# A change to a kernel

A Trainium2 kernel in Tile for eight cores. Each change is traced through the code before it is run; then its result is given, and at the end why.

## The inputs

From the reference program:

~~~python
kernel_name = 'mk_xattn_seq_d2_seqx_r2_c9be3d'
~~~

The reference program's inputs, by name, type and shape, before any split over the cores:

~~~text
x: bfloat16 [8, 100, 512]
ctx_1024: bfloat16 [8, 722, 512]
L0_xattn_wq: bfloat16 [512, 512]
L0_xattn_bq: bfloat16 [512]
L0_xattn_wk: bfloat16 [512, 512]
L0_xattn_bk: bfloat16 [512]
L0_xattn_wv: bfloat16 [512, 512]
L0_xattn_bv: bfloat16 [512]
L0_xattn_wo: bfloat16 [512, 512]
L0_xattn_bo: bfloat16 [512]
L0_xattn_ln1_g: bfloat16 [512]
L0_xattn_ln1_b: bfloat16 [512]
L0_xattn_ln2_g: bfloat16 [512]
L0_xattn_ln2_b: bfloat16 [512]
L0_xattn_w1: bfloat16 [512, 2048]
L0_xattn_b1: bfloat16 [2048]
L0_xattn_w2: bfloat16 [2048, 512]
L0_xattn_b2: bfloat16 [512]
L1_xattn_Wq: bfloat16 [512, 1024]
L1_xattn_Wk: bfloat16 [512, 1024]
L1_xattn_Wv: bfloat16 [512, 1024]
L1_xattn_Wfc: bfloat16 [1024, 512]
L1_xattn_gamma: bfloat16 [512]
L1_xattn_beta: bfloat16 [512]
~~~

## The kernel

This version passes the check below.

~~~python
from concourse import mybir
from concourse.libnrt import PhysicalAddress, get_dma_mask_from_physical, logical_to_physical_core_id
BF = mybir.dt.bfloat16
F32 = mybir.dt.float32
ACT = mybir.ActivationFunctionType
OP = mybir.AluOpType
AX = mybir.AxisListType
ENG = mybir.EngineType
SQ, SK, E = 100, 722, 512
SKP = 768
KT = 6
KN = [128] * 5 + [82]
TABLE = "natural_log_exp_and_others"
def input_shard_spec():
    b = ("core_a", "core_b", "hbm")
    return {"x": (b, None, None), "ctx_1024": (b, None, None)}
def kernel(tc, ins, outs):
    nc = tc.nc
    from contextlib import ExitStack
    from itertools import chain
    with ExitStack() as es:
        cst = es.enter_context(tc.sbuf_pool(name="cst", bufs=1))
        wk_ = es.enter_context(tc.sbuf_pool(name="work", bufs=3))
        pools = {}
        def psum(wide, narrow):
            if pools:
                pools["stack"].close()
            st = pools["stack"] = es.enter_context(ExitStack())
            pools["p1"] = st.enter_context(tc.psum_pool(name=f"p{wide}{len(names)}", bufs=wide, reuse_waits="tile"))
            pools["s"] = st.enter_context(tc.psum_pool(name=f"s{wide}{len(names)}", bufs=narrow, reuse_waits="tile"))
            names.append(wide)
        names = []
        es.enter_context(tc.manual_schedule(engines={ENG.PE, ENG.Activation, ENG.DVE, ENG.SP}))
        psum(2, 4)
        def T(shape, dt, name):
            return cst.tile(shape, dt, name=name)
        def P1T():
            return pools["p1"].tile([128, 2, 512], F32, name="p1")
        def S(shape=(128, 512), dt=F32):
            return pools["s"].tile(list(shape), dt, name="s")
        craw = T([128, KT, E], BF, "craw")
        xs = T([128, E], BF, "xs")
        ctx = ins["ctx_1024"]
        nc.sync.dma_start(out=craw[:, 0, :], in_=ctx[0, 0:128, :])
        nc.scalar.dma_start(out=craw[:, 1, :], in_=ctx[0, 128:256, :])
        nc.scalar.dma_start(out=craw[:, 2, :], in_=ctx[0, 256:384, :])
        nc.scalar.dma_start(out=craw[:, 3:5, :], in_=ctx[0, 384:640, :].rearrange("(t p) d -> p t d", p=128))
        def wtile(key, kt, n):
            return T([128, kt, n], BF, "w_" + key), ins[key][:, :].rearrange("(k p) n -> p k n", p=128)
        wk, wk_d = wtile("L0_xattn_wk", 4, 512)
        wq, wq_d = wtile("L0_xattn_wq", 4, 512)
        wv, wv_d = wtile("L0_xattn_wv", 4, 512)
        wo, wo_d = wtile("L0_xattn_wo", 4, 512)
        w1, w1_d = wtile("L0_xattn_w1", 4, 2048)
        w2, w2_d = wtile("L0_xattn_w2", 16, 512)
        Wk = [T([128, 4, 512], BF, f"Wk{i}") for i in range(2)]
        Wk_d = ins["L1_xattn_Wk"][:, :].rearrange("(k p) n -> p k n", p=128)
        Wq, Wq_d = wtile("L1_xattn_Wq", 4, 1024)
        Wv, Wv_d = wtile("L1_xattn_Wv", 4, 1024)
        Wf, Wf_d = wtile("L1_xattn_Wfc", 8, 512)
        for i in range(2):
            nc.sync.dma_start(out=Wv[:, 2 * i : 2 * i + 2, 0:512], in_=Wv_d[:, 2 * i : 2 * i + 2, 0:512])
        nc.sync.dma_start(out=craw[:82, 5, :], in_=ctx[0, 640:722, :])
        nc.sync.dma_start(out=xs[:SQ, :], in_=ins["x"][0, :, :])
        nc.sync.dma_start(out=Wk[0][:], in_=Wk_d[:, :, 0:512])
        nc.sync.dma_start(out=wk[:], in_=wk_d)
        nc.sync.dma_start(out=wq[:], in_=wq_d)
        nc.sync.dma_start(out=wv[:], in_=wv_d)
        nc.sync.dma_start(out=Wk[1][:], in_=Wk_d[:, :, 512:1024])
        nc.sync.dma_start(out=Wv[:, :, 512:1024], in_=Wv_d[:, :, 512:1024])
        nc.sync.dma_start(out=wo[:], in_=wo_d)
        for i in range(4):
            nc.sync.dma_start(out=w1[:, :, 512 * i : 512 * i + 512], in_=w1_d[:, :, 512 * i : 512 * i + 512])
        prmA = T([8, 128], BF, "prmA")
        prmC = T([12, 128], BF, "prmC")
        prmB = T([24, 128], BF, "prmB")
        for i, nme in enumerate(["ln1_g", "ln1_b"]):
            nc.scalar.dma_start(out=prmA[4 * i : 4 * i + 4, :], in_=ins["L0_xattn_" + nme][:].rearrange("(a b) -> a b", b=128))
        nc.scalar.preload_act_table_set(TABLE)
        ident = T([128, 128], BF, "ident")
        nc.gpsimd.memset(ident[:], 0.0)
        nc.gpsimd.affine_select(
            out=ident[:], in_=ident[:], compare_op=OP.not_equal, fill=1.0, base=0, pattern=[[-1, 128]], channel_multiplier=1
        )
        ones = T([1, 128], BF, "ones")
        nc.gpsimd.memset(ones[:], 1.0)
        eps_t = {}
        for e in (1e-5, 1e-6):
            t = T([128, 1], F32, "eps%d" % len(eps_t))
            nc.gpsimd.memset(t[:], e)
            eps_t[e] = t
        mv = T([128, KT + 1, 2], F32, "mv")
        nc.gpsimd.memset(mv[:], 1.0)
        for i, nme in enumerate(["bk", "bq", "bv"]):
            nc.gpsimd.dma_start(out=prmC[4 * i : 4 * i + 4, :], in_=ins["L0_xattn_" + nme][:].rearrange("(a b) -> a b", b=128))
        def bload(key):
            t = T([128, E], BF, "b_" + key)
            nc.gpsimd.dma_start(out=t[:], in_=ins[key][:].partition_broadcast(128))
            return t
        for i, (nme, r0, nr) in enumerate([("ln2_g", 0, 4), ("ln2_b", 4, 4), ("b1", 8, 16)]):
            nc.gpsimd.dma_start(out=prmB[r0 : r0 + nr, :], in_=ins["L0_xattn_" + nme][:].rearrange("(a b) -> a b", b=128))
        K0T = T([128, 4, SKP], BF, "K0T")
        QP = 112
        Q0T = T([128, 4, QP], BF, "Q0T")
        V0 = T([128, KT, 16, 33], BF, "V0")
        K1T = T([128, 8, SKP], BF, "K1T")
        V1 = T([128, KT, 16, 65], BF, "V1")
        Q1T = T([128, 8, SQ], BF, "Q1T")
        nc.gpsimd.memset(Q0T[:, :, SQ:QP], 0.0)
        nc.gpsimd.memset(K1T[:, :, SK:SKP], 0.0)
        nc.gpsimd.memset(V0[:, :, :, 32:33], 1.0)
        nc.gpsimd.memset(V1[:, :, :, 64:65], 1.0)
        sel1 = T([128, 128], BF, "sel1")
        nc.gpsimd.memset(sel1[:], 0.0)
        for r in range(2):
            nc.gpsimd.memset(sel1[64 * r : 64 * r + 1, :], 1.0)
        NM = 4
        ms = []
        for i in range(NM):
            m = T([128, 128], BF, f"m{i}")
            nc.gpsimd.memset(m[:], 0.0)
            ms.append(m)
        NP = 4
        pTs = []
        for i in range(NP):
            p = T([128, 2, KT, 128], BF, f"pT{i}")
            nc.gpsimd.memset(p[:, :, :, SQ:128], 0.0)
            pTs.append(p)
        xps = []
        for i in range(3):
            t = T([QP, 2, SKP], BF, f"xp{i}")
            nc.gpsimd.memset(t[:, :, SK:SKP], 0.0)
            xps.append(t)
        rows = T([1, 2, E], BF, "rows")
        nc.gpsimd.dma_start(out=rows[:, 0, :], in_=ins["L0_xattn_bo"][:].unsqueeze(0))
        b2B = bload("L0_xattn_b2")
        gaB = bload("L1_xattn_gamma")
        beB = bload("L1_xattn_beta")
        def rstd_of(out, var, eps):
            nc.scalar.activation(out, var, ACT.Ln, bias=eps_t[eps][: var.shape[0], :])
            nc.scalar.activation(out, out, ACT.Exp, scale=-0.5)
        every = T([128, 8, E], BF, "every")
        nc.gpsimd.memset(every[:SQ], 0.0)
        st = T([128, KT + 1, 6], F32, "st")
        rs = T([128, KT + 1, 1], F32, "rs")
        cn = T([128, KT, E], BF, "cn")
        xn = T([128, E], BF, "xn")
        cT = T([128, 4, SK], BF, "cT")
        nT = T([128, 4, SK], BF, "nT")
        def ln_stats(i, src, n):
            nc.vector.bn_stats(st[:n, i, :], src)
            nc.vector.bn_aggr(mv[:n, i, :], st[:n, i, :])
        def ln_apply(i, dst, src, n):
            nc.vector.tensor_scalar(dst, src, mv[:n, i, 0:1], rs[:n, i, :], OP.subtract, OP.mult)
        HK = [(0, 384), (384, 338)]
        def raw_tr(t):
            n = KN[t]
            ps = S((128, 4, 128), BF)
            for d in range(4):
                nc.tensor.transpose(ps[:, d, :n], craw[:n, t, d * 128 : (d + 1) * 128], ident[:n, :n])
            (nc.vector.tensor_copy if t < 2 else nc.scalar.copy)(cT[:, :, t * 128 : t * 128 + n], ps[:, :, :n])
        def ln_tr(hf, d, eng):
            k0, kw = HK[hf]
            ps = S((128, 384), BF)
            for t in range(3 * hf, 3 * hf + 3):
                n = KN[t]
                nc.tensor.transpose(
                    ps[:, t * 128 - k0 : t * 128 - k0 + n], cn[:n, t, d * 128 : (d + 1) * 128], ident[:n, :n]
                )
            if eng == 0:
                nc.vector.tensor_scalar(nT[:, d, k0 : k0 + kw], ps[:, :kw], G1[:, d : d + 1], B1[:, d : d + 1], OP.mult, OP.add)
            else:
                nc.scalar.activation(
                    nT[:, d, k0 : k0 + kw], ps[:, :kw], ACT.Identity, bias=B1[:, d : d + 1], scale=G1[:, d : d + 1]
                )
        def transp4(dst, src, scale=None, bias=None):
            ps = S((128, 4, 128), BF)
            for d in range(4):
                nc.tensor.transpose(ps[:, d, :SQ], src[:SQ, d * 128 : (d + 1) * 128], ident[:SQ, :SQ])
            if scale is None:
                nc.vector.tensor_copy(dst[:], ps[:, :, :SQ])
            else:
                for d in range(4):
                    nc.vector.tensor_scalar(
                        dst[:, d, :], ps[:, d, :SQ], scale[:, d : d + 1], bias[:, d : d + 1], OP.mult, OP.add
                    )
        def kproj(ps, j, w, src, hf):
            for d in range(4):
                yield nc.tensor.matmul(
                    ps, w[:, d, j * 128 : (j + 1) * 128], src[:, d, hf * 361 : hf * 361 + 361], start=d == 0, stop=d == 3
                )
        def vproj(ps, t, w, src, c0):
            for d in range(4):
                yield nc.tensor.matmul(
                    ps, src[:, d, t * 128 : t * 128 + KN[t]], w[:, d, c0 : c0 + 512], start=d == 0, stop=d == 3
                )
        def run(g):
            for _ in g:
                pass
        def k1_full(j):
            ps = P1T()
            for hf in range(2):
                run(kproj(ps[:, hf, :361], j % 4, Wk[j // 4], cT, hf))
            nc.scalar.copy(K1T[:, j, 0:SK].rearrange("p (h k) -> p h k", h=2), ps[:, :, :361])
        def bank(wide):
            if wide is None:
                return S()
            return P1T()[:, 0, :] if wide is True else wide
        onv = [False]
        def evac(dst, src):
            (nc.vector.tensor_copy if onv[0] else nc.scalar.copy)(dst, src)
        def k1_half(j, hf, wide=None):
            ps = bank(wide)
            yield from kproj(ps[:, :361], j % 4, Wk[j // 4], cT, hf)
            evac(K1T[:, j, hf * 361 : hf * 361 + 361], ps[:, :361])
        def k0_half(j, hf, wide=None):
            ps = bank(wide)
            yield from kproj(ps[:, :361], j, wk, nT, hf)
            if onv[0]:
                nc.vector.tensor_scalar(
                    K0T[:, j, hf * 361 : hf * 361 + 361], ps[:, :361], BK[:, j : j + 1], None, OP.add
                )
            else:
                nc.scalar.activation(
                    K0T[:, j, hf * 361 : hf * 361 + 361], ps[:, :361], ACT.Identity, bias=BK[:, j : j + 1]
                )
        def v1_half(t, hf, wide=None):
            n = KN[t]
            ps = bank(wide)
            yield from vproj(ps[:n, :], t, Wv, cT, hf * 512)
            evac(V1[:n, t, hf * 8 : hf * 8 + 8, 0:64], ps[:n, :].rearrange("p (h e) -> p h e", e=64))
        def v0_one(t, _, wide=None):
            n = KN[t]
            ps = bank(wide)
            yield from vproj(ps[:n, :], t, wv, nT, 0)
            evac(V0[:n, t, :, 0:32], ps[:n, :].rearrange("p (h e) -> p h e", e=32))
        def q_proj(dst, w, src, g, bias, n=4):
            ps = S((128, 4, 128), F32)
            for j in range(n):
                for d in range(4):
                    nc.tensor.matmul(
                        ps[:, j, :SQ], w[:, d, (g + j) * 128 : (g + j + 1) * 128], src[:, d, :], start=d == 0, stop=d == 3
                    )
            if bias is None:
                nc.scalar.copy(dst[:, g : g + n, :], ps[:, :n, :SQ])
            else:
                nc.vector.scalar_tensor_tensor(
                    dst[:, g : g + 4, :SQ],
                    ps[:, :, :SQ],
                    SC0,
                    bias.unsqueeze(2).to_broadcast([128, 4, SQ]),
                    OP.mult,
                    OP.add,
                )
        fill = []
        def unit(wide=None):
            f, a, b = fill.pop(0)
            return f(a, b, wide)
        def filler(k=1, on=False):
            onv[0] = on
            for _ in range(k):
                if fill:
                    run(unit())
            onv[0] = False
        warm = T([128, 512], BF, "warm")
        nc.vector.memset(warm[:], 0.0)
        wps = S()
        for i in range(5):
            nc.tensor.matmul(wps[:], warm[:, 0:128], warm[:])
        raw_tr(0)
        raw_tr(1)
        for t in range(5):
            ln_stats(t, craw[:, t, :], 128)
        run(v1_half(0, 0))
        raw_tr(2)
        run(v1_half(1, 0))
        raw_tr(3)
        raw_tr(4)
        run(v1_half(2, 0))
        raw_tr(5)
        rstd_of(rs[:, 0:3, 0], mv[:, 0:3, 1], 1e-5)
        run(v1_half(3, 0))
        ln_stats(5, craw[:82, 5, :], 82)
        ln_stats(6, xs[:SQ, :], SQ)
        for t in range(3):
            ln_apply(t, cn[:, t, :], craw[:, t, :], 128)
        pA_ps = S((128, 8), BF)
        nc.tensor.transpose(pA_ps[:, :8], prmA[:8, :], ident[:8, :8])
        PA = T([128, 8], F32, "PA")
        nc.vector.tensor_copy(PA[:], pA_ps[:, :8])
        G1, B1 = PA[:, 0:4], PA[:, 4:8]
        rstd_of(rs[:, 3:7, 0], mv[:, 3:7, 1], 1e-5)
        for t in range(3, 6):
            ln_apply(t, cn[: KN[t], t, :], craw[: KN[t], t, :], KN[t])
        ln_apply(6, xn[:SQ, :], xs[:SQ, :], SQ)
        run(v1_half(4, 0))
        for d in range(4):
            ln_tr(0, d, d % 2)
        run(v1_half(5, 0))
        k1_full(0)
        for d in range(4):
            ln_tr(1, d, d % 2)
        pC_ps = S((128, 12), BF)
        nc.tensor.transpose(pC_ps[:, :12], prmC[:12, :], ident[:12, :12])
        PC = T([128, 12], F32, "PC")
        nc.vector.tensor_copy(PC[:], pC_ps[:, :12])
        BK, BQ, BV = [PC[:, 4 * i : 4 * i + 4] for i in range(3)]
        SC0 = 1.0 / 32**0.5
        nc.vector.tensor_scalar(BQ, BQ, SC0, None, OP.mult)
        xnT = T([128, 4, SQ], BF, "xnT")
        transp4(xnT, xn, G1, B1)
        k1_full(1)
        run(k0_half(0, 0))
        run(k0_half(0, 1))
        q_proj(Q0T, wq, xnT, 0, BQ)
        run(k1_half(2, 0))
        OT0 = T([128, 4, SQ], BF, "OT0")
        neg1 = T([128, 2], F32, "neg1")
        nc.gpsimd.memset(neg1[:], -1.0)
        class Attn:
            def __init__(self, L):
                self.L = L
                self.QT, self.KT_, self.V, self.OT = (Q0T, K0T, V0, OT0) if L == 0 else (Q1T, K1T, V1, None)
                self.dh = 32 if L == 0 else 64
                self.R = 4 if L == 0 else 2
                self.sel = None if L == 0 else sel1
                self.scale = 1.0 / 32**0.5 if L == 0 else 1.0 / 8.0
                self.copy = nc.scalar.copy if L else nc.vector.tensor_copy
                self.mT = {}
                self.oq = None
                self.ready = None
                self.OTs = {}
                self.done = []
                self.n = 0
            def loc(self, p, k):
                h = 2 * p + k
                return h // self.R, (h % self.R) * self.dh
            def p1(self, p, k):
                j, a = self.loc(p, k)
                m = ms[p % NM]
                tl = P1T()
                for hf in range(2):
                    yield nc.tensor.matmul(
                        tl[:SQ, hf, :361],
                        self.QT[a : a + self.dh, j, :],
                        self.KT_[a : a + self.dh, j, hf * 361 : hf * 361 + 361],
                    )
                nc.vector.tensor_reduce(m[:SQ, a : a + 1], tl[:SQ, :, :361], AX.XY, OP.max, negate=True)
            def mt(self, p, ps):
                m = ms[p % NM]
                nc.tensor.transpose(ps[:, :SQ], m[:SQ, :], ident[:SQ, :SQ])
            def mt_copy(self, p, ps):
                mT = wk_.tile([128, SQ], BF, name="mT")
                self.copy(mT[:], ps[:, :SQ])
                self.mT[p] = mT
            def mtfin(self, p, upto=8, copy=None):
                ps = S((128, 3, 128), BF)
                mo = cst.tile([128, 3, SQ], BF, name=f"mo{self.n}")
                self.n += 1
                lo = hi = 1
                if p is not None:
                    nc.tensor.transpose(ps[:, 0, :SQ], ms[p % NM][:SQ, :], ident[:SQ, :SQ])
                    self.mT[p] = mo[:, 0, :]
                    lo = 0
                for j, oq in [x for x in self.done if x[0] <= upto]:
                    nc.tensor.transpose(ps[:, hi, :SQ], oq[:SQ].rearrange("p h e -> p (h e)"), ident[:SQ, :SQ])
                    self.OTs[j] = mo[:, hi, :]
                    hi += 1
                self.done = [x for x in self.done if x[0] > upto]
                (copy or self.copy)(mo[:, lo:hi, :], ps[:, lo:hi, :SQ])
            def p2(self, p, k, h, s=None):
                j, a = self.loc(p, k)
                dh = self.dh
                k0, k1 = ((0, 3, 6) if k and not self.L else (0, 2, 6))[h : h + 2]
                n = k1 - k0
                if s is None:
                    s = S()
                for i in range(n):
                    kt = k0 + i
                    yield nc.tensor.matmul(
                        s[:, i * SQ : (i + 1) * SQ],
                        self.KT_[a : a + dh, j, kt * 128 : kt * 128 + 128],
                        self.QT[a : a + dh, j, :],
                        start=i == 0,
                        stop=False,
                    )
                yield nc.tensor.matmul(
                    s[:, : n * SQ],
                    self.sel[a : a + dh, :],
                    self.mT[p][a : a + dh, :].unsqueeze(1).to_broadcast([dh, n, SQ]),
                    start=False,
                    stop=True,
                )
                nc.scalar.activation(
                    pTs[p % NP][:, k, k0:k1, :SQ],
                    s[:, : n * SQ].rearrange("p (k q) -> p k q", q=SQ),
                    ACT.Exp,
                    scale=self.scale,
                )
            def av(self, p):
                dh = self.dh
                w = dh + 1
                bank = S()
                o = bank[:, : 2 * w].rearrange("p (k e) -> p k e", k=2)
                ready, self.ready = self.ready, None
                if ready:
                    ft = bank[:, 256:320].bitcast(BF)
                    self.fin_tr(ready, ft)
                for k in (1, 0):
                    h = 2 * p + k
                    for kt in range(KT):
                        n = KN[kt]
                        nc.tensor.matmul(
                            o[:, k, :], pTs[p % NP][:n, k, kt, :], self.V[:n, kt, h, :], start=kt == 0, stop=kt == KT - 1
                        )
                ri = wk_.tile([128, 2], F32, name="ri")
                if self.L and p < 5:
                    os = wk_.tile([128, 2, w], F32, name="os")
                    nc.scalar.copy(os[:SQ], o[:SQ])
                    oq = T([128, 2, dh], BF, f"oqd{p}")
                    nc.gpsimd.tensor_tensor(ri[:SQ, :], os[:SQ, :, dh], neg1[:SQ, :], OP.pow)
                    nc.gpsimd.tensor_tensor(
                        oq[:SQ], os[:SQ, :, 0:dh], ri[:SQ, :].unsqueeze(2).to_broadcast([SQ, 2, dh]), OP.mult
                    )
                    self.done.append((p, oq))
                    return
                if self.L:
                    nc.vector.reciprocal(ri[:SQ, :], o[:SQ, :, dh])
                    oq = T([128, 2, dh], BF, f"oqd{p}")
                    nc.vector.tensor_tensor(
                        oq[:SQ], o[:SQ, :, 0:dh], ri[:SQ, :].unsqueeze(2).to_broadcast([SQ, 2, dh]), OP.mult
                    )
                    self.done.append((p, oq))
                    return
                nc.vector.reciprocal(ri[:SQ, :], o[:SQ, :, dh])
                if p % 2 == 0:
                    self.oq = wk_.tile([128, 4, dh], BF, name="oq0")
                c = 2 * (p % 2)
                nc.vector.tensor_tensor(
                    self.oq[:SQ, c : c + 2, :],
                    o[:SQ, :, 0:dh],
                    ri[:SQ, :].unsqueeze(2).to_broadcast([SQ, 2, dh]),
                    OP.mult,
                )
                if p % 2:
                    self.ready = (p // 2, self.oq)
                if ready:
                    self.fin_copy(ready, ft)
            def fin_tr(self, ready, ps):
                nc.tensor.transpose(ps[:, :SQ], ready[1][:SQ].rearrange("p h e -> p (h e)"), ident[:SQ, :SQ])
            def fin_copy(self, ready, ps):
                j = ready[0]
                nc.vector.tensor_scalar(self.OT[:, j, :], ps[:, :SQ], BV[:, j : j + 1], None, OP.add)
            def fin(self):
                ready, self.ready = self.ready, None
                ps = S((128, 128), BF)
                self.fin_tr(ready, ps)
                self.fin_copy(ready, ps)
        def inter(*gens):
            gens = [g for g in gens if g is not None]
            while gens:
                for g in list(gens):
                    try:
                        next(g)
                    except StopIteration:
                        gens.remove(g)
        def step(*gens, n=1):
            for _ in range(n):
                for g in gens:
                    next(g, None)
        fill += [(k0_half, 1, 0), (k0_half, 1, 1)] + [(v0_one, t, 0) for t in range(KT)]
        fill += [(k0_half, j, hf) for j in (2, 3) for hf in range(2)]
        fill += [(k1_half, 2, 1)] + [(k1_half, j, hf) for j in range(3, 8) for hf in range(2)]
        fill += [(v1_half, t, 1) for t in range(KT)]
        A = Attn(0)
        mx = [T([128, 2], F32, f"mx{i}") for i in range(4)]
        psum(3, 2)
        def scores(b):
            tl = [P1T(), P1T()]
            for hf in range(2):
                for k in range(2):
                    j, a = A.loc(b, k)
                    nc.tensor.matmul(
                        tl[k][:QP, hf, :361],
                        Q0T[a : a + 32, j, :],
                        K0T[a : a + 32, j, hf * 361 : hf * 361 + 361],
                    )
            for k in range(2):
                nc.vector.tensor_reduce(mx[b % 4][:QP, k : k + 1], tl[k][:QP, :, :361], AX.XY, OP.max, negate=True)
            return tl
        def expo(b, k, tl):
            nc.scalar.activation(
                xps[b % 3][:, k, 0:SK].rearrange("p (h c) -> p h c", h=2),
                tl[k][:QP, :, :361],
                ACT.Exp,
                bias=mx[b % 4][:QP, k : k + 1],
            )
        def transpose(b, k0, k1):
            nc.sync.dma_start_transpose(
                out=pTs[b % NP][:, k0:k1].rearrange("p h k q -> p (h k) q")[:, :, :QP],
                in_=xps[b % 3][:, k0:k1, :].rearrange("p h k -> p (h k)"),
            )
        def fin():
            if A.ready:
                A.fin()
        for b in range(8):
            d = b - 3
            tl = scores(b)
            filler(1)
            expo(b, 0, tl)
            if b == 7:
                transpose(b, 0, 1)
            if d >= 0:
                A.av(d)
            else:
                filler(1, True)
            expo(b, 1, tl)
            transpose(b, 1 if b == 7 else 0, 2)
            nc.sync.dma_start(out=w2[:, 2 * b : 2 * b + 2, :], in_=w2_d[:, 2 * b : 2 * b + 2, :])
            filler(1)
        nc.sync.dma_start(out=Wq[:], in_=Wq_d)
        nc.sync.dma_start(out=Wf[:], in_=Wf_d)
        filler(1, True)
        A.av(5)
        filler(1)
        filler(1, True)
        A.av(6)
        filler(1)
        psum(2, 4)
        A.av(7)
        psx = P1T()
        psx = psx[:, 0, :]
        nc.tensor.matmul(psx[:SQ, :], ident[:SQ, :SQ], xs[:SQ, :], start=True, stop=False)
        nc.tensor.matmul(psx[:SQ, :], ones[0:1, :SQ], rows[0:1, 0, :], start=False, stop=False)
        for j in range(3):
            nc.tensor.matmul(psx[:SQ, :], OT0[:, j, :], wo[:, j, :], start=False, stop=False)
        A.fin()
        filler(1)
        nc.tensor.matmul(psx[:SQ, :], OT0[:, 3, :], wo[:, 3, :], start=False, stop=True)
        PB = T([128, 24], F32, "PB")
        st2 = T([128, 6], F32, "st2")
        mv2 = T([128, 2], F32, "mv2")
        rs2 = T([128, 1], F32, "rs2")
        yn = T([128, E], BF, "yn")
        nc.vector.bn_stats(st2[:SQ, :], psx[:SQ, :])
        nc.vector.bn_aggr(mv2[:SQ, :], st2[:SQ, :])
        rstd_of(rs2[:SQ, :], mv2[:SQ, 1:2], 1e-5)
        pB_ps = S((128, 24), BF)
        nc.tensor.transpose(pB_ps[:, :24], prmB[:24, :], ident[:24, :24])
        nc.vector.tensor_copy(PB[:], pB_ps[:, :24])
        filler(3)
        G2, B2, BH = PB[:, 0:4], PB[:, 4:8], PB[:, 8:24]
        nc.vector.tensor_scalar(yn[:SQ, :], psx[:SQ, :], mv2[:SQ, 0:1], rs2[:SQ, :], OP.subtract, OP.mult)
        ynT = T([128, 4, SQ], BF, "ynT")
        nc.scalar.preload_act_table(ACT.Gelu)
        transp4(ynT, yn, G2, B2)
        filler(1)
        x1b = T([128, E], BF, "x1b")
        nc.vector.tensor_tensor(x1b[:SQ, :], psx[:SQ, :], b2B[:SQ, :], OP.add)
        hT = T([128, 16, SQ], BF, "hT")
        for g in range(4):
            ps = S((128, 4, 128))
            for j in range(4):
                i = 4 * g + j
                for d in range(4):
                    nc.tensor.matmul(
                        ps[:, j, :SQ], w1[:, d, i * 128 : (i + 1) * 128], ynT[:, d, :], start=d == 0, stop=d == 3
                    )
            for j in range(4):
                i = 4 * g + j
                nc.scalar.activation(hT[:, i, :], ps[:, j, :SQ], ACT.Gelu, bias=BH[:, i : i + 1])
        ps = [S((128, 2, 128)) for _ in range(2)]
        for d in range(4):
            nc.tensor.matmul(
                ps[d // 2][:, d % 2, :SQ], x1b[:SQ, d * 128 : (d + 1) * 128], ident[:SQ, :SQ], start=d % 2 == 0, stop=False
            )
        for i in range(16):
            for d in range(4):
                nc.tensor.matmul(
                    ps[d // 2][:, d % 2, :SQ],
                    w2[:, i, d * 128 : (d + 1) * 128],
                    hT[:, i, :],
                    start=False,
                    stop=i == 15 and d % 2 == 1,
                )
        nc.scalar.preload_act_table_set(TABLE)
        x2T = T([128, 4, SQ], BF, "x2T")
        nc.vector.tensor_copy(x2T[:, 0:2, :], ps[0][:, :, :SQ])
        nc.scalar.copy(x2T[:, 2:4, :], ps[1][:, :, :SQ])
        filler(1)
        q_proj(Q1T, Wq, x2T, 0, None, 1)
        q_proj(Q1T, Wq, x2T, 1, None, 3)
        A = Attn(1)
        def fc(j):
            nc.tensor.matmul(psz[:SQ, :], A.OTs[j], Wf[:, j, :], start=False, stop=j == 7)
        def section(b, c):
            pa, pb = (A.p1(b, 0), A.p1(b, 1)) if b < 8 else (iter(()), iter(()))
            if c >= 0:
                s10, s00, s11, s01 = S(), S(), S(), S()
                q10, q00, q11, q01 = A.p2(c, 1, 0, s10), A.p2(c, 0, 0, s00), A.p2(c, 1, 1, s11), A.p2(c, 0, 1, s01)
            else:
                q10 = q00 = q11 = q01 = iter(())
            step(pa)
            step(q10, n=4)
            step(pa, pa)
            step(q11, n=4)
            step(q00, n=2)
            step(q11)
            step(q00, n=2)
            step(q11)
            step(q01, n=4)
            step(pb)
            step(q01)
            step(pb, pb)
            if b == 0:
                q_proj(Q1T, Wq, x2T, 4, None)
            if b < 2:
                filler(1)
            return q01
        for b in range(8):
            c, d = b - 2, b - 3
            last = section(b, c)
            if b:
                A.mtfin(b - 1, d - 2)
            step(last)
            if d >= 0:
                A.av(d)
        last = section(8, 6)
        step(last)
        A.mtfin(7, 3, nc.vector.tensor_copy)
        A.av(5)
        psz = P1T()
        psz = psz[:, 0, :]
        for d in range(4):
            nc.tensor.matmul(psz[:SQ, d * 128 : (d + 1) * 128], x2T[:, d, :], ident[:], start=d == 0, stop=False)
        fc(0)
        last = section(9, 7)
        step(last)
        fc(1)
        fc(2)
        A.mtfin(None, 5, nc.vector.tensor_copy)
        A.av(6)
        fc(3)
        fc(4)
        fc(5)
        A.mtfin(None, 6)
        A.av(7)
        fc(6)
        A.mtfin(None)
        fc(7)
        st3 = T([128, 6], F32, "st3")
        mv3 = T([128, 2], F32, "mv3")
        rs3 = T([128, 1], F32, "rs3")
        nc.vector.bn_stats(st3[:SQ, :], psz[:SQ, :])
        nc.vector.bn_aggr(mv3[:SQ, :], st3[:SQ, :])
        rstd_of(rs3[:SQ, :], mv3[:SQ, 1:2], 1e-6)
        zn = T([128, E], F32, "zn")
        nc.vector.scalar_tensor_tensor(zn[:SQ, :], psz[:SQ, :], mv3[:SQ, 0:1], gaB[:SQ, :], OP.subtract, OP.mult)
        mine = T([128, E], BF, "mine")
        nc.vector.scalar_tensor_tensor(mine[:SQ, :], zn[:SQ, :], rs3[:SQ, :], beB[:SQ, :], OP.mult, OP.add)
        with tc.collective(replica_groups=[list(range(8))], shared_outs=[every[:SQ]], sems=1) as cc:
            (recv,) = cc.sems
            for arm in tc.SwitchCoreId([ENG.Pool]):
                rank = arm.logical % 8
                root = logical_to_physical_core_id(arm.logical - rank, arm.node_id_4, trn_type="TRN2")
                if rank:
                    to = PhysicalAddress.from_phys(root)
                    cc.remote_dma(
                        every[:SQ, rank, :],
                        mine[:SQ, :],
                        remote_sem=recv,
                        pid=to.pnc,
                        routing_id=to.rid,
                        dma_engine_mask=get_dma_mask_from_physical(arm.pa.phys, root),
                    )
                else:
                    cc.wait_entry_barrier(synchronizes=[every[:SQ]])
                    inc = 0
                    for r in range(1, 8):
                        src = logical_to_physical_core_id(arm.logical + r, arm.node_id_4, trn_type="TRN2")
                        inc += bin(get_dma_mask_from_physical(src, root)).count("1")
                    cc.wait_inc(recv, inc, acquire=[every[:SQ]])
        out = outs[0]
        nc.scalar.dma_start(out=out[0, :, :], in_=mine[:SQ, :])
        nc.sync.dma_start(out=out[1:8, :, :].rearrange("r p f -> p r f"), in_=every[:SQ, 1:8, :])
~~~

## The check

Each version is built for the chip and then run in the instruction-level simulator with its race detector on. The run must end, and the outputs must be finite and agree with the reference within bounds. A version can fail by a data race, a semaphore race, a deadlock, NaN or inf, wrong values, a read of memory that it has not written, or a refusal by the build. The simulator fills memory that was never written with NaN and refuses most reads of bytes that still belong to an earlier tile. Tile gives a tile its slot at its first write; tiles of one tag take their slots in the order in which the code first writes them, while other ready work may be reordered; a deadlock over slots is found when the kernel is built.

## Change 1, to the kernel above

~~~diff
--- before.py
+++ after.py
@@ -503,24 +503,29 @@
         def fin():
             if A.ready:
                 A.fin()
-        for b in range(8):
-            d = b - 3
-            tl = scores(b)
-            filler(1)
-            expo(b, 0, tl)
-            if b == 7:
-                transpose(b, 0, 1)
-            if d >= 0:
-                A.av(d)
-            else:
-                filler(1, True)
+        def second(b, tl):
             expo(b, 1, tl)
             transpose(b, 1 if b == 7 else 0, 2)
             nc.sync.dma_start(out=w2[:, 2 * b : 2 * b + 2, :], in_=w2_d[:, 2 * b : 2 * b + 2, :])
+        prev = None
+        for b in range(8):
+            d = b - 3
+            if b:
+                filler(1)
+                second(b - 1, prev)
+                if d >= 0:
+                    A.av(d)
+                else:
+                    filler(1, True)
+            prev = scores(b)
             filler(1)
+            expo(b, 0, prev)
+            if b == 7:
+                transpose(b, 0, 1)
+        filler(1)
+        second(7, prev)
         nc.sync.dma_start(out=Wq[:], in_=Wq_d)
         nc.sync.dma_start(out=Wf[:], in_=Wf_d)
-        filler(1, True)
         A.av(5)
         filler(1)
         filler(1, True)
~~~

### Trace

1. Inventory of the diff.
   - `second(b, tl)` is new. It holds `expo(b, 1, tl)`, the remaining transpose and the w2 load of block b. It touches P1 tile `tl[1]`, `xps[b%3]`, `pTs[b%4]` and w2 columns 2b and 2b+1.
   - The loop now runs one filler, `second(b-1, prev)`, then `A.av(d)` or `filler(1, True)`. After that come `scores(b)`, a filler, `expo(b, 0)` and, for b=7, `transpose(7, 0, 1)`.
   - After the loop come `filler(1)` and `second(7, prev)`. The old `filler(1, True)` before `A.av(5)` is gone.
   - Affected resources are the order of the `fill` list, PSUM tag p1 (3 slots of 2 banks), tag s (2 slots), `mx[b%4]`, `xps`, `pTs` and the SP queue.

2. The fill list by index:
   - 0,1: `k0_half` j=1
   - 2..7: `v0_one` t=0..5
   - 8,9: `k0_half` j=2
   - 10,11: `k0_half` j=3
   - 12: `k1_half(2,1)`
   - 13..22: `k1_half` j=3..7
   - 23..28: `v1_half(t,1)`

   That is 29 units. A reader emitted before its unit would read unwritten bytes, because dependencies follow emission order.

3. Pops in the new loop.
   - b=0: `scores(0)`, then 1 pop.
   - b=1: pop 2, `second(0)`, pop 3 (d=-2), `scores(1)`, pop 4.
   - b=2: pop 5, `second(1)`, pop 6 (d=-1), `scores(2)`, pop 7.
   - b=3: pop 8, `second(2)`, `av(0)`, `scores(3)`, pop 9.
   - b=4: pop 10, `second(3)`, `av(1)`, `scores(4)`, pop 11.
   - b=5: pops 12 and 13. b=6: 14 and 15. b=7: 16 and 17.
   - The tail `filler(1)` is pop 18.

4. Does `scores(b)` always find K0T? `loc` gives j = (2b+k)//4 = b//2. `scores(0)` and `scores(1)` read j=0, written by `run(k0_half(0, 0))` and `run(k0_half(0, 1))`. `scores(2)` reads j=1 and needs 2 pops; it has 6. `scores(4)` reads j=2 and needs indices 8 and 9, so 10 pops; it has exactly 10. `scores(6)` reads j=3 and needs 12; it has 14. The b=4 case has no margin but holds.

5. Does `av(0)` find all of V0? It reads `self.V[:n, kt, h, :]` for kt 0..5, so indices 2..7 must be popped, which is 8 pops. The leading `filler(1)` of b=3 is the eighth and is `v0_one(5)`. It writes rows :82 and columns 0:32, and column 32 comes from the memset to 1.0. The read is covered, again exactly.

6. Pops after the loop. After 18: 19 and 20 follow `av(5)`, 21 follows `av(6)`, 22 follows `A.fin()`, 23 to 25 are `filler(3)`, 26 follows `transp4(ynT...)`, and 27 follows the x2T copies. The two `if b < 2: filler(1)` calls pop 28 and 29, so the list empties. In the old order it emptied at the x2T filler: 19 in the loop, 20, 21, 22, 23, 24, 27, 28, 29. The new order therefore moves `v1_half(4,1)` and `v1_half(5,1)` into sections 0 and 1.

7. Layer 1 readers. K1T for j up to 7 needs 23 pops and has 27 before `section(0, -2)`. The V1 second half serves heads 8..15. `av(p)` reads heads 2p and 2p+1, so p=4 is the first reader, emitted at b=7 (d=4), after section 1. `av(0..3)` read heads 0..7, written by the earlier `v1_half(t, 0)` calls. No read comes ahead of its write.

8. Slots for the moved fillers in sections 0 and 1. Tag s has 4 slots there under `psum(2, 4)`. With c=-2 and c=-1 no `s10..s01` is taken. In section 0, `q_proj` takes one s tile and its scalar copy is emitted before the filler. The filler takes one and evacuates with `nc.scalar.copy`. `mtfin(0, ...)` follows with one. The two p1 tiles have had their reduces emitted by then. Every slot has a releaser earlier in program order.

9. Tag p1 inside the attention loop has 3 slots. `scores(b)` first-writes two tiles. The tiles of b-1 have as last readers `expo(b-1, 0)`, emitted at the end of trip b-1, and `expo(b-1, 1)`, inside `second(b-1)`, emitted before `scores(b)`. For b=1, slots 0 and 1 are free in program order and slot 2 is untouched. For b=4 and b=7 at most one pair is live. Could PE block on an ACT instruction that is itself behind a PE instruction issued later? `expo(b-1, 1)` needs the matmuls and reduces of b-1 and, from block 3 on, the earlier transpose out of its `xps` buffer, all emitted earlier. The emission order is thus an executable serial order for the in-order PE, ACT, DVE and SP queues, so no cycle forms.

10. Tag s has 2 slots. Each filler uses one s tile and each `av` uses one, with `ft` inside the same bank. All readers are emitted before the next s tile but one. `fin_tr` writes into the `av` bank first, then the groups of k=1 and k=0 follow, as in the unchanged `av`. Its transpose result does not accumulate, so a later clearing of bits leaves its data.

11. `xps[b%3]` and `pTs[b%4]`. `second(b-1)` writes `pTs[(b-1)%4]`, whose previous content is block b-5, read by `av(b-5)` at trip b-2. At trip 7, `transpose(7, 0, 1)` writes `pTs[3][:, 0]`; `av(3)` was emitted in trip 6. `av(4)` reads `pTs[0]`, filled by `second(4)` in trip 5. `av(5)` reads `pTs[1]`, filled in trip 6. `av(6)` reads `pTs[2]`, filled by `second(6)` in trip 7, and `av(7)` follows `second(7)`. For xps, `expo(3, 0)` overwrites `xps[0][:, 0]` after `transpose(0, 0, 2)` was emitted in trip 1, and Tile draws the write-after-read wait. No data is replaced before its reader.

12. Coverage. The `av` calls are 0..4 in the loop, then 5, 6, 7, once each and in order, so the `ready` and `oq0` hand-offs are unchanged. `second` runs for 0..7, so w2 gets all 16 slices and both halves of each block are exponentiated before being transposed. For b=7, `transpose(7, 0, 1)` covers k=0 and `second(7)` covers k=1. `prev` is None only at b=0, where `if b:` skips it.

13. Transposing streams. The Trainium skill's DMA page says two streams that both transpose can corrupt each other. All `dma_start_transpose` calls stay on `nc.sync`, one stream, and none moved to another engine.

14. Operand legality of units that now run with `on=True`. Pops 3, 6 and 20 are indices 2, 5 and 19: `v0_one(0)`, `v0_one(3)` and `k1_half(6,1)`. All evacuate by `nc.vector.tensor_copy` from fp32 PSUM into bf16 SBUF, which the PSUM access rules allow. The `mx` bias columns keep their 4-deep rotation; `expo(b, 1)` reads `mx[b%4]` before `scores(b+1)` writes another tile. The units moved around the Gelu phase evacuate by Copy, which the skill's ScalarE page lists in every table set.

15. Weighing. No fault was reached. The riskiest accesses are `av(0)` on V0 with exactly 8 pops and `scores(4)` on K0T j=2 with exactly 10. The leading `filler(1)` of trips 3 and 4 closes both. The delayed V1 units land two sections in, well ahead of `av(4)`. The forecast is that the version passes.

Verdict before the run: it passes the check (chance of passing: 93 in 100).

### Result

The version passed the check.

## Why change 1 passed

A near version read memory that it had not written, or went out of bounds:

~~~text
concourse.bass_interp.WorkerFailure: Worker process crashed during simulation: 1 (exit code 1), 2 (exit code 1), 3 (exit code 1), 4 (exit code 1), 5 (exit code 1), 6 (exit code 1), 7 (exit code 1), 8 (exit code 1)
Worker 1 raised RuntimeError: Attempt to read data for sbuf tensor V0_167 (id: 29) accessed memory that's partially uninitialized
(The other workers' errors are in this exception's `raised`, and on stderr.)
~~~

From that version to this one:

~~~diff
--- before.py
+++ after.py
@@ -516,5 +516,5 @@
                 if d >= 0:
                     A.av(d)
-                elif b == 2:
+                else:
                     filler(1, True)
             prev = scores(b)
~~~

`A.av(0)` is emitted in trip b=3 and reads every V0 key tile through `self.V[:n, kt, h, :]` for kt 0 to 5, so fill units 0 to 7 must be emitted first. The change gives 1 pop in trip 0, 3 in trip 1, 3 in trip 2 and the leading `filler(1)` of trip 3: exactly 8, the last being `v0_one(5)`. The line that keeps this is `else:` over `filler(1, True)`, which also runs at b=1.

The near version has `elif b == 2:`, which skips that pop at b=1. Recounted: 1, then 2 and 3, then 4 to 6, then 7. `v0_one(5)` is still in `fill` when `av(0)` is emitted. Tile 5 of V0 then has only its column of ones from the memset, and the message names V0 as "partially uninitialized", which fits. The message gives no instruction, but only `av` reads V0, and `v0_one(5)` is popped after `scores(3)`, before `av(1)`, so the reader is `av(0)`.

That version would also have 9 pops, one short, at `scores(4)`, whose second half of K0T j=2 needs 10; not run that far. The deciding rule comes from the code and the check's statement: a read depends only on writes emitted before it, and unwritten memory read by a matmul, as in `av`, is refused.

On a chip. No chip run of this version is shown, and a pass in the simulator leaves that open.

The trace in hindsight. The forecast was right, and for the right cause. Step 5 decided it: 8 pops against 8 units before `av(0)`, with step 3's counts, which recount correctly. Step 4's 10 against 10 also holds.

Step 14 is false in one item: "Pops 3, 6 and 20 are indices 2, 5 and 19: ... `k1_half(6,1)`". Index 19 is `k1_half(6,0)`; indices 13 to 22 run in pairs from j=3. Its conclusion is untouched.

Step 15 credits the leading `filler(1)` of trips 3 and 4, which is incomplete: the counts also rest on both `filler(1, True)` calls at b=1 and b=2. The pass settles the slot doubts of steps 8 to 10.

To carry over. When a software-pipelined loop pops work units from a shared list, recount the pops emitted before each first reader of those units' outputs, including pops in branches that run only on the first trips.
